# A change to a kernel

A Trainium2 kernel in raw Bass. Each change is traced through the code before it is run; then its result is given, and at the end why.

## The inputs

The reference program's inputs, by name, type and shape:

~~~text
x: float32 [128, 128, 128]
adj: float32 [128, 128]
L0_gnn_Wg0: float32 [128, 128]
L0_gnn_bg0: float32 [128]
L0_gnn_Wg1: float32 [128, 128]
L0_gnn_bg1: float32 [128]
L0_gnn_Wih: float32 [4, 512, 128]
L0_gnn_Whh: float32 [4, 512, 128]
L0_gnn_bih: float32 [4, 512]
L0_gnn_bhh: float32 [4, 512]
L1_gnn_W: float32 [128, 384]
L2_gnn_W1: float32 [256, 128]
L2_gnn_b1: float32 [256]
L2_gnn_g1: float32 [256]
L2_gnn_be1: float32 [256]
L2_gnn_W2: float32 [128, 256]
L2_gnn_b2: float32 [128]
L2_gnn_g2: float32 [128]
L2_gnn_be2: float32 [128]
L3_gnn_W: float32 [3, 128, 128]
L3_gnn_bias: float32 [128]
~~~

## The kernel

This version passes the check below. Parts that the changes do not touch are left out, as marked.

~~~python
from contextlib import ExitStack
import concourse.bass as bass
from concourse import mybir
ALU = mybir.AluOpType
ACT = mybir.ActivationFunctionType
AX = mybir.AxisListType
F32 = mybir.dt.float32
F32R = mybir.dt.float32r
BF16 = mybir.dt.bfloat16
P = 128
EPS = 1e-5
MASKED = -1e30
# ... lines 13 to 15 left out
HALF = LC // 2
GB = 4
GC = GB * P
HEADS = 4
DH = P // HEADS
SKIPS = 4
I, F, G, O = range(4)
SP_ORDER = """
# ... lines 24 to 26 left out
PE_ORDER = """
# ... lines 28 to 83 left out
DVE_ORDER = """
# ... lines 85 to 136 left out
POOL_ORDER = """
# ... lines 138 to 161 left out
def wait_if(eng, sem, value):
    if not (isinstance(value, int) and value <= 0):
        eng.wait_ge(sem, value)
def gnn_stack(nc, x_sbd, adj, adjT, Wg0, bg0, Wg1, bg1, WihT, WhhT, bih, bhh, Wqkv, W1T, b1, g1, be1,
# ... lines 166 to 169 left out
    STEPS = lstm_steps()
# ... lines 171 to 178 left out
    def cycles(order, do):
        for at, (what, n, unit) in enumerate(order):
            do(at, what, n, unit, unit % LANES, unit // LANES)
    def groups(eng, order, do, pairs=2):
        for head in range(2 * pairs):
            for what, part, late in order:
                if head >= late:
                    do(what, part, head - late, (head - late) % 2)
        with eng.Fori(pairs, GROUPS // 2) as i:
            for head in range(2):
                for what, part, late in order:
                    do(what, part, i * 2 + (head - late), (head - late) % 2)
        for head in range(GROUPS, GROUPS + max(late for _, _, late in order)):
            for what, part, late in order:
                if late > head - GROUPS:
                    do(what, part, head - late, (head - late) % 2)
# ... lines 195 to 208 left out
    with ctx:
        def sb(name, cols, dt=F32):
            return ctx.enter_context(nc.sbuf_tensor(name, [P, cols], dt))
        def sem(name):
            return ctx.enter_context(nc.semaphore(name))
        def lane_sems(name):
            return [sem(f"{name}_{s}") for s in range(LANES)]
        banks = ctx.enter_context(nc.psum_tensor("banks", [P, 8, 512], F32))
        xs_all = sb("x_all", B * P)
        consts = sb("consts", 1024)
# ... lines 219 to 226 stand in the diff
            def __init__(self, whole, at=0):
                self.whole, self.at = whole, at
            def take(self, cols):
                self.at += cols
                assert self.at <= self.whole.shape[1], (self.at, self.whole.shape)
                return self.whole[:, self.at - cols:self.at]
        def pair(pool, cols):
            return (pool.take(cols), pool.take(cols))
        def cut(hl, a, b):
            return (hl[0][:, a:b], hl[1][:, a:b])
# ... lines 237 to 244 left out
        small = [c.take(6 * LB + 6 * LB) for _ in range(LANES)]
        maxes = c.take(GB * HEADS)
# ... lines 247 to 253 stand in the diff
        order = list(range(1, LANES)) + [0]
        mid_h = {lane: (pair(r, LC), pair(r, LC)) for lane in order}
# ... lines 256 to 258 left out
        wih_r = pair(r, SKIPS * 4 * P)
        whh_r = pair(r, (SKIPS - 1) * 4 * P)
# ... lines 261 to 263 left out
        f = Area(early.enter_context(nc.sbuf_tensor("early_scratch", [P, LANES * 9 * HALF], F32)))
# ... lines 265 to 267 left out
        gate_f = [[g[:, j * HALF:(j + 1) * HALF] for j in range(4)] for g in gate_all]
        cell_f = [f.take(HALF) for _ in range(LANES)]
# ... lines 270 to 307 stand in the diff
        vals = [fm.take(GB * HEADS * DH) for _ in range(2)]
        attT = fm.take(GC)
        rden, sums = fm.take(GB * HEADS), [fm.take(GB * HEADS) for _ in range(2)]
        y_f, x2_f = fm.take(GC), fm.take(GC)
        mid.close()
        f3 = Area(sb("late_scratch", 21 * GC))
# ... lines 314 to 324 left out
        mask_in, lstm_weights_hi = sem("mask_in"), sem("lstm_weights_hi")
        late_weights_in = sem("late_weights_in")
# ... lines 327 to 347 left out
        def mm3(pe, out, wt, mv, start=True, stop=True):
            pe.matmul(out, wt[0], mv[0], start=start, stop=False)
            pe.matmul(out, wt[1], mv[0], start=False, stop=False)
            return pe.matmul(out, wt[0], mv[1], start=False, stop=stop)
        def each_batch(ap):
            return ap.unsqueeze(1).broadcast_to([P, LB // 2, P])
        def f32(ap):
            return ap.bitcast(F32)
# ... lines 356 to 363 left out
        def turned(ap):
# ... lines 365 to 390 left out
        def ln_statistics(dve, y, s, nb, work, base, done, negate=False):
# ... lines 392 to 397 left out
            nc.vector.scalar_tensor_tensor(out=m2, in0=st[:, :, 2], scalar=P * EPS, in1=st[:, :, 5],
                                           op0=ALU.add, op1=ALU.add).then_inc(work, 1)
            dve.wait_ge(work, base + 2)
            nc.vector.scalar_tensor_tensor(out=q, in0=d, scalar=0.25, in1=d, op0=ALU.mult, op1=ALU.mult)
            nc.vector.scalar_tensor_tensor(out=mean, in0=d, scalar=-0.5 if negate else 0.5, in1=st[:, :, 4],
                                           op0=ALU.mult, op1=ALU.subtract if negate else ALU.add).then_inc(work, 1)
            dve.wait_ge(work, base + 3)
            nc.vector.scalar_tensor_tensor(out=var, in0=m2, scalar=1.0 / P, in1=q,
                                           op0=ALU.mult, op1=ALU.add).then_inc(done, 1)
        def ln_moments(pool, s, nb, work, base, done):
# ... lines 408 to 410 left out
            nc.gpsimd.tensor_tensor(m2, st[:, :, 2], st[:, :, 5], ALU.add).then_inc(work, 1)
            pool.wait_ge(work, base + 2)
            nc.gpsimd.tensor_tensor(half, d, minus_half[:, 0:nb], ALU.mult)
            nc.gpsimd.tensor_scalar(m2, m2, 1.0 / P, EPS, ALU.mult, ALU.add).then_inc(work, 1)
            pool.wait_ge(work, base + 3)
            nc.gpsimd.tensor_tensor(q, half, half, ALU.mult)
            nc.gpsimd.tensor_tensor(mean, half, st[:, :, 4], ALU.subtract).then_inc(work, 1)
            pool.wait_ge(work, base + 4)
            nc.gpsimd.tensor_tensor(var, m2, q, ALU.add).then_inc(done, 1)
# ... lines 420 to 427 left out
        def ln_apply(dst, y, s, nb):
            _, (_, _, _, mean, _, rstd) = ln_cols(s, nb)
            for b in range(nb):
                ins = nc.vector.tensor_scalar(dst[:, b * P:(b + 1) * P], y[:, b * P:(b + 1) * P],
                                              mean[:, b:b + 1], rstd[:, b:b + 1], ALU.subtract, ALU.mult)
            return ins
        def late_cols(u):
# ... lines 435 to 441 stand in the diff
        prob_turned, probT_kept, attended = sem("prob_turned"), sem("probT_kept"), sem("attended")
        y_sums = sem("y_sums")
        att_kept, att_turned, inverted, summed = sem("att_kept"), sem("att_turned"), sem("inverted"), sem("summed")
        y_made = sem("y_made")
        att_work, var2, rstd2, x2_kept = sem("att_work"), sem("var2"), sem("rstd2"), sem("x2_kept")
        shift2 = sem("shift2")
        ATT_WORK = 4
        hat_work_done, hat_pow, hat_product, hat_turned = (sem("hat_work_done"), sem("hat_pow"),
# ... lines 450 to 456 stand in the diff
        aggb_hi, aggb_lo, w1b_sums, hid_kept = sem("aggb_hi"), sem("aggb_lo"), sem("w1b_sums"), sem("hid_kept")
# ... lines 458 to 475 left out
        def _(sp):
            def load(dst, src, sem=weights_in):
                sp.dma_start(dst, src).then_inc(sem, 16)
            def weights_behind(unit):
                if unit == 2:
                    load(raw["ih"], WihT, lstm_weights_in)
                    load(bias_parts[:, 0:SKIPS * 4], bih, lstm_weights_in)
# ... lines 483 to 489 stand in the diff
            load(raw["bg0"], bg0.unsqueeze(0).broadcast_to([P, P]))
            load(raw["bg1"], bg1.unsqueeze(0).broadcast_to([P, P]))
            ORDER = order_of(SP_ORDER)
            def do(at_event, what, n, unit, lane, rr):
                if what == "load":
# ... lines 495 to 501 left out
            for dst, src in ((raw2["w1"], W1T), (raw2["w2"], W2T), (raw2["w3"], W3), (nadj, adj), (nadjT, adjT)):
                sp.dma_start(dst, src).then_inc(late_weights_in, 16)
            sp.dma_start(out_bias, bias3.unsqueeze(1)).then_inc(late_weights_in, 16)
            for j, v in enumerate((b1, g1, be1)):
                sp.dma_start(bn_cols[:, 2 * j:2 * j + 2], v).then_inc(late_weights_in, 16)
            for j, v in enumerate((b2, g2, be2)):
                sp.dma_start(bn_cols[:, 6 + j:7 + j], v.unsqueeze(1)).then_inc(late_weights_in, 16)
            def rows(g):
                return slice(g * GB, g * GB + GB) if isinstance(g, int) else bass.ds(g * GB, GB)
            def put_away(g):
                sp.wait_ge(x2_kept, g + 1)
                sp.dma_start(x2_away[:, rows(g), :], by_batch(x2_f, GB)).then_inc(x2_stored, 16)
# ... lines 514 to 535 left out
        LATE = 5 + 1 + 6
        @block.gpsimd
        def _(pool):
            nc.gpsimd.memset(ident, 0.0).then_inc(ident_zero, 1)
            nc.gpsimd.memset(minus_half, -0.5).then_inc(pow_ready, 1)
            nc.gpsimd.memset(ones_sq, 1.0).then_inc(ones_made, 1)
# ... lines 542 to 546 left out
            for n, (name, (hi, lo)) in enumerate(splits):
                pool.wait_ge(weights_hi, n + 1)
                nc.gpsimd.tensor_tensor(lo, raw[name], f32(hi), ALU.subtract).then_inc(weights_lo, 1)
            pool.wait_ge(pow_ready, 1)
            ORDER = order_of(POOL_ORDER)
            def do(at_event, what, n, unit, lane, rr):
# ... lines 553 to 560 left out
            do_unit = do
            def last_unit():
                cycles(ORDER[-1:], do_unit)
            def mix_masks():
                pool.wait_ge(late_weights_in, 16 * LATE)
                for k, (comp, sign) in enumerate(((ALU.is_equal, 1), (ALU.is_gt, 1), (ALU.is_gt, -1))):
                    nc.gpsimd.affine_select(out=raw2["adjk"][:, k * P:(k + 1) * P], in_=nadjT, compare_op=comp, fill=0.0,
                                            base=0, pattern=[[-sign, P]], channel_multiplier=sign).then_inc(adjk_made, 1)
            def do(what, part, g, place):
                if what == "copy":
# ... lines 571 to 577 left out
                    wait_if(pool, x_turned, g)
                    nc.gpsimd.tensor_copy(xg, xcols(g)).then_inc(xg_copied, 1)
# ... lines 580 to 586 left out
                if what == "padd":
                    pool.wait_ge(y_made, g + 1)
                    nc.gpsimd.tensor_tensor(y_f, y_f, xcols(g), ALU.add).then_inc(y_sums, 1)
                if what == "rstd":
                    ln_moments(pool, 0, GB, att_work, g * ATT_WORK, var2)
                    pool.wait_ge(var2, g + 1)
                    ln_rstd(0, GB).then_inc(rstd2, 1)
# ... lines 594 to 602 stand in the diff
                  .then_inc(hat_pow, 1)
            def split_late_weights():
# ... lines 605 to 611 stand in the diff
            pool.wait_ge(bn_var, 2)
            nc.gpsimd.tensor_tensor(bn_work[:, 8:9], bn_work[:, 6:7], minus_half[:, 0:1], ALU.pow)\
              .then_inc(bn_rstd, 1)
            def do(what, part, g, place):
                pool.wait_ge(late_var, g + 1)
                wait_if(pool, out_ready, g - 5)
                wait_if(pool, x3_kept, min(g - 1, GROUPS) if isinstance(g, int) else g - 1)
                _, _, _, mean, var, rstd = late_cols(place % 2)
# ... lines 620 to 626 left out
                else:
                    nc.gpsimd.tensor_tensor(shift_cols[:, (place % 2) * GB:(place % 2) * GB + GB],
                                            mean[:, GB:2 * GB], rstd[:, GB:2 * GB], ALU.mult).then_inc(shift4, 1)
# ... lines 630 to 637 left out
        def _(act):
            def copy(dst, src):
                return nc.scalar.activation(dst, src, ACT.Copy)
            act.wait_ge(weights_in, 16 * NCONV)
            for name, (hi, _) in splits:
                copy(hi, raw[name]).then_inc(weights_hi, 1)
            act.wait_ge(rows_zero, 1)
            for row in (0, 32, 64):
                copy(bias0_rows[row:row + 1, :], raw["bg0"][row:row + 1, :]).then_inc(rows_hi, 1)
            copy(bias1_rows, raw["bg1"]).then_inc(rows_hi, 1)
            act.wait_ge(rowsum_product, 1)
# ... lines 649 to 656 stand in the diff
            def do(at_event, what, n, unit, lane, rr):
                if what == "split":
                    act.wait_ge(x_loaded[lane], rr * 16 + 16)
                    copy(x_r[lane][0], x_in[lane]).then_inc(x_hi[lane], 1)
                if what == "gcn":
                    for half in range(2):
                        cols = slice(half * HALF, (half + 1) * HALF)
# ... lines 664 to 666 left out
                        if n == 0 or n == 2:
                            copy(mid_r[lane][0][:, cols], sums).then_inc(gcn_hi[lane], 1)
                        elif n == 1:
                            nc.scalar.activation(h_r[lane][0][:, cols], sums, ACT.Relu).then_inc(gcn_hi[lane], 1)
# ... lines 671 to 673 left out
                if what == "gates":
                    step = STEPS[n]
                    cols = step_cols(step)
# ... lines 677 to 687 left out
                if what == "tanh":
                    cols = step_cols(STEPS[n])
                    act.wait_ge(cells[lane], rr * NSTEP + n + 1)
                    nc.scalar.activation(gate_f[lane][G][:, 0:cols], cell_f[lane][:, 0:cols], ACT.Tanh)\
                      .then_inc(cell_tanh[lane], 1)
            def with_weights(at_event, what, n, unit, lane, rr):
                do(at_event, what, n, unit, lane, rr)
                if (what, n, unit) in CHUNK_BEHIND:
                    weights_high(CHUNK_BEHIND[(what, n, unit)])
            cycles(ORDER, with_weights)
# ... lines 698 to 708 stand in the diff
                    act.wait_ge(k_sums, g + 1)
                    wait_if(act, scores, g)
                    copy(k_f, home("keys")).then_inc(k_kept, 1)
                if what == "queries":
                    act.wait_ge(q_sums, g + 1)
                    wait_if(act, scores, g)
                    nc.scalar.activation(q_f, home("queries"), ACT.Copy, scale=DH ** -0.5).then_inc(q_kept, 1)
                if what == "values":
                    act.wait_ge(v_sums, g + 1)
                    wait_if(act, attended, (g - 1) * GB)
                    copy(vals[place], home("values")).then_inc(v_kept, 1)
# ... lines 720 to 722 left out
                if what == "probT":
                    act.wait_ge(prob_turned, g * GB + part + 1)
                    wait_if(act, attended, (g - 1) * GB + part + 1)
                    copy(probT[part], home("probT", part)).then_inc(probT_kept, 1)
                if what == "att":
                    act.wait_ge(attended, g * GB + GB)
                    wait_if(act, att_turned, g)
# ... lines 730 to 754 stand in the diff
                for m in range(2):
                    act.wait_ge(w1b_sums, g * 2 + m + 1)
# ... lines 757 to 759 left out
            def second_sums(i, u):
                g = i * 2 + u
                act.wait_ge(w2_sums, g + 1)
                copy(xcols(g), banks[:, 4 + u, :]).then_inc(z_kept, 1)
# ... lines 764 to 776 left out
            def do(what, part, g, place):
# ... lines 778 to 781 left out
                if what == "mixed":
# ... lines 783 to 785 left out
                    copy(mix_f[place % 2][:, at:at + 3 * P], banks[:, 2 + part, 0:3 * P]).then_inc(mixes_kept, 1)
# ... lines 787 to 790 left out
                if what == "norm":
                    act.wait_ge(shift4, g + 5)
                    wait_if(act, out_stored[place % 2], (g - place % 2) * 8)
                    _, _, _, _, _, rstd = late_cols(place % 2)
# ... lines 795 to 800 left out
            late_groups(act, [("norm", 0, 6), ("sums", 0, 4), ("scaled", 0, 0), ("mixed", 0, 3), ("mixed", 1, 3), ("mixed", 2, 3),
                              ("mixed", 3, 3)], do)
        @block.vector
        def _(dve):
            def bias_rows():
# ... lines 806 to 809 left out
                for row, rows, whole in ((64, bias0_rows, raw["bg0"]), (32, bias1_rows, raw["bg1"]),
                                         (32, rowsum_rows, bank(0, 3)[:, 0:P])):
                    nc.vector.tensor_tensor(rows[row:row + 1, :], whole[row:row + 1, :], f32(rows[row:row + 1, :]),
                                            ALU.subtract).then_inc(rows_made, 1)
# ... lines 814 to 822 left out
                    nc.vector.tensor_scalar(mask[:, b * P:(b + 1) * P], raw["adj"], 0.0, MASKED,
                                            ALU.is_equal, ALU.mult)
# ... lines 825 to 829 left out
            ORDER = order_of(DVE_ORDER)
            def do(at_event, what, n, unit, lane, rr):
# ... lines 832 to 835 left out
                if what == "gcn":
                    for half in range(2):
                        cols = slice(half * HALF, (half + 1) * HALF)
# ... lines 839 to 841 left out
                        if n == 0 or n == 2:
                            nc.vector.tensor_tensor(mid_r[lane][1][:, cols], sums, f32(mid_r[lane][0][:, cols]),
                                                    ALU.subtract).then_inc(gcn_lo[lane], 1)
                        elif n == 1:
                            nc.vector.scalar_tensor_tensor(out=h_r[lane][1][:, cols], in0=sums, scalar=0.0,
                                                           in1=f32(h_r[lane][0][:, cols]), op0=ALU.max,
                                                           op1=ALU.subtract).then_inc(gcn_lo[lane], 1)
                        else:
                            nc.vector.scalar_tensor_tensor(out=time_major(h_r[lane][1][:, cols]),
                                                           in0=turned(sums), scalar=0.0,
                                                           in1=f32(time_major(h_r[lane][0][:, cols])), op0=ALU.max,
                                                           op1=ALU.subtract).then_inc(gcn_lo[lane], 1)
                if what == "cell":
                    step = STEPS[n]
                    p, t, _, _, gates = step
                    cols = step_cols(step)
# ... lines 858 to 861 left out
                    if t == 0:
                        nc.vector.tensor_tensor(cell, gi, gg, ALU.mult).then_inc(cells[lane], 1)
                    else:
# ... lines 865 to 867 left out
                        nc.vector.tensor_tensor(cell, gf, cell, ALU.mult).then_inc(cell_parts[lane], 1)
                        dve.wait_ge(cell_parts[lane], later + 1)
                        nc.vector.tensor_tensor(cell, cell, gi, ALU.add).then_inc(cells[lane], 1)
                if what == "hidden":
                    step = STEPS[n]
                    p, t, _, _, gates = step
# ... lines 874 to 878 left out
                    nc.vector.tensor_tensor(view(src), like_windows(gate_f[lane][O], step),
                                            like_windows(gate_f[lane][G], step), ALU.mult).then_inc(states[lane], 1)
# ... lines 881 to 885 left out
                if what == "residual":
                    for half in range(2):
                        cols = slice(half * HALF, (half + 1) * HALF)
# ... lines 889 to 898 left out
            def with_weights(at_event, what, n, unit, lane, rr):
                do(at_event, what, n, unit, lane, rr)
                what = "gates" if what == "low" else what
                if (what, n, unit) in CHUNK_BEHIND:
                    weights_low(CHUNK_BEHIND[(what, n, unit)])
                if (what, n, unit) == ("gcn", 1, 1):
# ... lines 905 to 912 stand in the diff
                nc.vector.tensor_tensor(nadj, nadj, ident, ALU.add)
                nc.vector.tensor_tensor(nadjT, nadjT, ident, ALU.add).then_inc(hat_work_done, 1)
                dve.wait_ge(hat_work_done, 1)
                nc.vector.tensor_reduce(out=hat_work[:, 0:1], in_=nadj, axis=AX.X, op=ALU.add)
                nc.vector.tensor_reduce(out=hat_work[:, 1:2], in_=nadjT, axis=AX.X, op=ALU.add)
                nc.vector.tensor_tensor(diag, nadj, ident, ALU.mult).then_inc(hat_work_done, 1)
                dve.wait_ge(hat_work_done, 2)
                nc.vector.tensor_reduce(out=hat_work[:, 2:3], in_=diag, axis=AX.X, op=ALU.add)
                nc.vector.tensor_tensor(hat_work[:, 3:4], hat_work[:, 0:1], hat_work[:, 1:2], ALU.add)\
                  .then_inc(hat_work_done, 1)
                dve.wait_ge(hat_work_done, 3)
                nc.vector.tensor_tensor(hat_work[:, 4:5], hat_work[:, 3:4], hat_work[:, 2:3], ALU.subtract)\
                  .then_inc(hat_work_done, 1)
            def hat_scaled():
                dve.wait_ge(hat_pow, 1)
                nc.vector.tensor_scalar(diag, ident, hat_work[:, 5:6], None, ALU.mult).then_inc(hat_work_done, 1)
                nc.vector.tensor_scalar(nadjT, nadjT, hat_work[:, 5:6], None, ALU.mult).then_inc(hat_work_done, 1)
# ... lines 930 to 943 stand in the diff
                    largest = maxes[:, part * n:(part + 1) * n].rearrange("q (h b) -> q h b", h=HEADS)
                    nc.vector.tensor_reduce(out=largest, in_=score, axis=AX.X, op=ALU.max).then_inc(row_max, 1)
                    dve.wait_ge(row_max, g * 2 + part + 1)
                    wait_if(dve, prob_turned, (g - 1) * GB + 2 * part + 2)
                    nc.vector.tensor_tensor(heads_of(prob[part]), score,
                                            largest.unsqueeze(3).broadcast_to([P, HEADS, GB // 2, P]),
                                            ALU.subtract).then_inc(shifted, 1)
                    if isinstance(g, int) and g == 0 and part == 1:
                        hat_sums()
                if what == "sum":
                    dve.wait_ge(exps, g * 2 + part + 1)
                    wait_if(dve, y_made, g - 1)
# ... lines 956 to 966 stand in the diff
                    dve.wait_ge(att_turned, g + 1)
                    wait_if(dve, x2_kept, g)
                    parts = [ap.rearrange("q (n d) -> q n d", d=DH) for ap in (y_f, home("back"))]
                    nc.vector.tensor_tensor(parts[0], parts[1], rden.unsqueeze(2).broadcast_to([P, GB * HEADS, DH]),
                                            ALU.mult).then_inc(y_made, 1)
                if what == "stats":
                    if isinstance(g, int) and g == 0:
# ... lines 974 to 977 left out
                if what == "agg_low":
                    dve.wait_ge(agg_kept, g + 1)
                    nc.vector.tensor_tensor(agg_r[place][1], home("aggregate"), f32(agg_r[place][0]), ALU.subtract)\
                      .then_inc(agg_lo, 1)
                if what == "stats_of":
                    dve.wait_ge(w1_sums, g * 2 + part + 1)
# ... lines 984 to 991 stand in the diff
                ins = nc.vector.bn_aggr(bn_work[:, 2 * m:2 * m + 2], bn1_v[:, m, :, :].rearrange("q g k -> q (g k)"))
# ... lines 993 to 995 left out
            nc.vector.tensor_tensor(bn_work[:, 4:6], mv[:, :, 0], bn_cols[:, 0:2], ALU.add).then_inc(bn_work_done, 1)
            nc.vector.tensor_scalar(bn_work[:, 6:8], mv[:, :, 1], EPS, None, ALU.add).then_inc(bn_var, 1)
# ... lines 998 to 1009 left out
            def agg_parts(i, u):
# ... lines 1011 to 1014 left out
                nc.vector.tensor_tensor(agg_r[u][1], xcols(g), f32(agg_r[u][0]), ALU.subtract).then_inc(aggb_lo, 1)
# ... lines 1016 to 1040 left out
            nc.vector.tensor_scalar(bn_work[:, 6:7], bn_work[:, 1:2], EPS, None, ALU.add).then_inc(bn_var, 1)
# ... lines 1042 to 1049 left out
            nc.vector.scalar_tensor_tensor(out=bn_work[:, 14:15], in0=bn_work[:, 12:13], scalar=bn_work[:, 10:11],
                                           in1=bn_cols[:, 8:9], op0=ALU.mult, op1=ALU.add).then_inc(bn_work_done, 1)
# ... lines 1052 to 1092 left out
            def norm_third(g, place):
                _, _, _, mean, _, rstd = late_cols(place % 2)
# ... lines 1095 to 1121 left out
        def _(pe):
# ... lines 1123 to 1138 left out
            ORDER = order_of(PE_ORDER)
            def do(at_event, what, n, unit, lane, rr):
# ... lines 1141 to 1166 left out
                if what == "lstm":
                    step = STEPS[n]
                    p, t, _, _, gates = step
# ... lines 1170 to 1197 left out
                            ins = pe.transpose(bank(banks_of, half)[:, b * P:(b + 1) * P], state, ident)
                        ins.then_inc(h_turned[lane], 1)
# ... lines 1200 to 1210 stand in the diff
                at = [v[0:2] for v in ATTENTION].index((what, part))
                behind = ATTENTION[at][2]
                for _ in range(10 * len(ATTENTION)):
                    at -= 1
                    if at < 0:
                        at, behind = at + len(ATTENTION), behind - 1
# ... lines 1217 to 1225 left out
            def do(what, part, g, place):
                if what in ("turn", "keys", "queries", "values", "probT", "back", "aggregate", "first") \
                        or (what, part) == ("attend", 0):
                    bank_free(what, part, g)
                if what == "turn":
                    pe.wait_ge(xg_copied, g + 1)
                    for b in range(GB):
# ... lines 1233 to 1248 stand in the diff
                        banks_free(len(ORDER) + 1)
                    wait_if(pe, shifted, g * 2)
                    for h in range(HEADS):
                        pe.matmul(banks[:, h, :], ident_bf[:, :], mask[:, :], start=True, stop=False)
                    pe.wait_ge(k_kept, g + 1)
                    pe.wait_ge(q_kept, g + 1)
                    for b in range(GB):
                        for h in range(HEADS):
                            rows, cols = slice(h * DH, (h + 1) * DH), slice(b * P, (b + 1) * P)
                            ins = pe.matmul(banks[:, h, cols], q_f[rows, cols], k_f[rows, cols], start=False,
                                            stop=b == GB - 1)
                    ins.then_inc(scores, 1)
                if what == "probT":
                    pe.wait_ge(exps, g * 2 + part // 2 + 1)
                    for h in range(HEADS):
# ... lines 1264 to 1275 stand in the diff
                    for h in range(HEADS):
                        rows, of = slice(h * DH, (h + 1) * DH), (part * HEADS + h) * DH
                        ins = pe.matmul(banks[rows, HOME[(what, part)], part * P:(part + 1) * P],
                                        vals[place][:, of:of + DH], probT[part][:, h * P:(h + 1) * P],
                                        start=True, stop=True)
                    ins.then_inc(attended, 1)
                if what == "back":
                    pe.wait_ge(att_kept, g + 1)
                    for b in range(GB):
# ... lines 1285 to 1297 stand in the diff
            pe.wait_ge(bn1_done, 2 * GROUPS)
            def first_again(i, u):
                g = i * 2 + u
                pe.wait_ge(aggb_lo, g + 1)
                for m in range(2):
                    wait_if(pe, hid_kept, (g - 2) * 2 + m + 1)
                    mm3(pe, banks[:, 2 * u + m, :], cut(w1_r, m * P, (m + 1) * P), agg_r[u]).then_inc(w1b_sums, 1)
# ... lines 1305 to 1328 left out
            def do(what, part, g, place):
# ... lines 1330 to 1392 left out
~~~

## The check

Each version is built for the chip and then run in the instruction-level simulator with its race detector on. The run must end, and the outputs must be finite and agree with the reference within bounds. A version can fail by a data race, a semaphore race, a deadlock, NaN or inf, wrong values, a read of memory that it has not written, or a refusal by the build. The simulator fills memory that was never written with NaN and refuses most reads of bytes that still belong to an earlier tile. The race detector takes semaphore waits and drains, with what follows from them, as order. Queue order serves between TensorE's matmuls and transposes, except in the row-tile case below; on another engine it does not order a compute instruction's write after an earlier compute instruction's read, whatever the distance. It also counts as data races, when nothing orders them, two engines on one PSUM bank and 32-partition quadrant, reads included; two matmuls from different row tiles of one tiling mode into one bank and quadrant; and two Pool instructions in which different Q7 cores both read or both write the same 16 partitions, the cores being counted from each operand's start partition. A wait on an engine's compute instruction covers its earlier compute instructions. Most reads of SBUF or PSUM bytes last written under another tensor's name are refused, padding included.

## Change 1, to the kernel above

~~~diff
--- before.py
+++ after.py
@@ -219,8 +219,8 @@
         mask = sb("mask", GC, BF16)
         ident_bf = sb("ident_bf", P, BF16)
         HOME = {("aggregate", 0): 4, ("attend", 0): 7, ("attend", 1): 7, ("attend", 2): 7, ("attend", 3): 7,
-                ("back", 0): 7, ("first", 0): 6, ("first", 1): 5, ("keys", 0): 4, ("probT", 0): 5, ("probT", 1): 6,
-                ("probT", 2): 6, ("probT", 3): 5, ("queries", 0): 6, ("turn", 0): 7, ("values", 0): 4}
+                ("back", 0): 7, ("first", 0): 5, ("first", 1): 5, ("keys", 0): 6, ("probT", 0): 6, ("probT", 1): 6,
+                ("probT", 2): 6, ("probT", 3): 6, ("queries", 0): 5, ("turn", 0): 4, ("values", 0): 5}
         def home(what, part=0):
             return banks[:, HOME[(what, part)], :]
         class Area:
@@ -247,7 +247,7 @@
         shift_cols = c.take(2 * GB)
         hat_work = c.take(8)
         ones_sq = c.take(P)
-        wqkv_r = pair(Area(sb("wqkv_rounded", 2 * 3 * P, F32R)), 3 * P)
+        wqkv = sb("wqkv", 3 * P)[:, :]
         early = ExitStack()
         r = Area(early.enter_context(nc.sbuf_tensor("early_rounded", [P, LANES * 4 * LC + 2 * (7 * 4 + 3) * P + 4 * P],
                                                     F32R)))
@@ -270,38 +270,34 @@
         hs_f = [g[O] for g in gate_f]
         w = Area(xs_all)
         raw = {"ih": w.take(SKIPS * 4 * P), "hh": w.take((SKIPS - 1) * 4 * P), "g0": w.take(P), "g1": w.take(P),
-               "adjT": w.take(P), "qkv": w.take(3 * P), "adj": w.take(P), "bg0": w.take(P),
+               "adjT": w.take(P), "adj": w.take(P), "bg0": w.take(P),
                "bg1": w.take(P)}
         splits = [("adjT", adjT_r), ("g0", wg0_r), ("g1", wg1_r)]
         G4 = 4 * P
         CHUNKS = [("ih", wih_r, 0), ("ih", wih_r, 1), ("hh", whh_r, 0), ("ih", wih_r, 2), ("hh", whh_r, 1),
-                  ("ih", wih_r, 3), ("hh", whh_r, 2), ("qkv", wqkv_r, 0)]
+                  ("ih", wih_r, 3), ("hh", whh_r, 2)]
         CHUNK_BEHIND = {event: n for n, event in enumerate((
-            ("gcn", 1, 0), ("gcn", 1, 1), ("gcn", 2, 0), ("gcn", 3, 0), ("gcn", 2, 1), ("gcn", 3, 1),
-            ("gates", 1, 0), ("gates", 0, 1)))}
+            ("gcn", 1, 0), ("gcn", 1, 1), ("gcn", 2, 0), ("gcn", 3, 0), ("gcn", 2, 1), ("gcn", 3, 1), ("gates",
+            1, 0)))}
         def chunk(n):
             name, (hi, lo), k = CHUNKS[n]
-            cols = slice(0, 3 * P) if name == "qkv" else slice(k * G4, (k + 1) * G4)
+            cols = slice(k * G4, (k + 1) * G4)
             return raw[name][:, cols], hi[:, cols], lo[:, cols]
         early.close()
-        kept_r = Area(sb("kept_rounded", 6 * GC + 2 * 3 * P, F32R))
+        kept_r = Area(sb("kept_rounded", 4 * GC + 2 * 2 * P, F32R))
         w1_r = pair(kept_r, 2 * P)
-        hatT_r = pair(kept_r, P)
         assert kept_r.whole.shape[1] + 14 * P <= (LANES - 1) * 4 * LC
         kept = Area(sb("kept_scratch", 14 * P + GROUPS * 18))
         raw2 = {"w1": kept.take(2 * P), "w2": kept.take(2 * P), "w3": kept.take(3 * P), "hatT": kept.take(P),
                 "adjk": kept.take(3 * P)}
         nadj, nadjT, diag = kept.take(P), kept.take(P), kept.take(P)
-        splits2 = [("w1", w1_r), ("hatT", hatT_r)]
+        splits2 = [("w1", w1_r)]
         bn1_stats = kept.take(GROUPS * 2 * 6)
         bn2_stats = kept.take(GROUPS * 6)
-        x2_r = pair(kept_r, GC)
         agg_r = [pair(kept_r, GC) for _ in range(2)]
         mid = ExitStack()
-        rm = Area(mid.enter_context(nc.sbuf_tensor("attention_rounded", [P, 2 * GC], F32R)))
-        xT_r = pair(rm, GC)
-        fm = Area(mid.enter_context(nc.sbuf_tensor("attention_scratch", [P, 17 * GC], F32)))
-        xg = fm.take(GC)
+        fm = Area(mid.enter_context(nc.sbuf_tensor("attention_scratch", [P, 18 * GC], F32)))
+        xg, xT_f = fm.take(GC), fm.take(GC)
         q_f, k_f = fm.take(GC), fm.take(GC)
         prob = [fm.take(2 * HEADS * P) for _ in range(2)]
         probT = [fm.take(HEADS * P) for _ in range(GB)]
@@ -435,7 +431,7 @@
             t = late_small[:, u * 24 * GB:(u + 1) * 24 * GB]
             st = t[:, 0:12 * GB].rearrange("q (b k) -> q b k", k=6)
             return [st] + [t[:, (12 + 2 * j) * GB:(14 + 2 * j) * GB] for j in range(5)]
-        xg_copied, x_turned, xT_hi, xT_lo = sem("xg_copied"), sem("x_turned"), sem("xT_hi"), sem("xT_lo")
+        xg_copied, x_turned, xT_kept = sem("xg_copied"), sem("x_turned"), sem("xT_kept")
         k_sums, k_kept, q_sums, q_kept = sem("k_sums"), sem("k_kept"), sem("q_sums"), sem("q_kept")
         v_sums, v_kept = sem("v_sums"), sem("v_kept")
         scores, row_max, shifted, exps = sem("scores"), sem("row_max"), sem("shifted"), sem("exps")
@@ -450,7 +446,7 @@
                                                            sem("hat_product"), sem("hat_turned"))
         adjk_made = sem("adjk_made")
         late_hi, late_lo = sem("late_hi"), sem("late_lo")
-        x2_hi, x2_lo, agg_sums, agg_kept, agg_hi, agg_lo = (sem("x2_hi"), sem("x2_lo"), sem("agg_sums"),
+        agg_sums, agg_kept, agg_hi, agg_lo = (sem("agg_sums"),
                                                             sem("agg_kept"), sem("agg_hi"), sem("agg_lo"))
         w1_sums, bn1_done = sem("w1_sums"), sem("bn1_done")
         bn_work_done, bn_var, bn_rstd = sem("bn_work_done"), sem("bn_var"), sem("bn_rstd")
@@ -483,7 +479,7 @@
                     load(bias_parts[:, SKIPS * 4:2 * SKIPS * 4], bhh, lstm_weights_in)
                     load(raw["hh"], WhhT, lstm_weights_in)
                     load(raw["adj"], adj, mask_in)
-                    load(raw["qkv"], Wqkv, mask_in)
+                    load(wqkv, Wqkv, mask_in)
             load(raw["adjT"], adjT)
             load(raw["g0"], Wg0)
             load(raw["g1"], Wg1)
@@ -594,9 +590,6 @@
                     pool.wait_ge(rstd2, g + 1)
                     _, (_, _, _, mean, _, rstd) = ln_cols(0, GB)
                     nc.gpsimd.tensor_tensor(shift_cols[:, 0:GB], mean, rstd, ALU.mult).then_inc(shift2, 1)
-                if what == "x2_low":
-                    pool.wait_ge(x2_hi, g + 1)
-                    nc.gpsimd.tensor_tensor(x2_r[1], x2_f, f32(x2_r[0]), ALU.subtract).then_inc(x2_lo, 1)
             def prepare():
                 pool.wait_ge(hat_work_done, 4)
                 nc.gpsimd.tensor_tensor(hat_work[:, 5:6], hat_work[:, 4:5], minus_half[:, 0:1], ALU.pow)\
@@ -605,7 +598,7 @@
                 for n, (name, (hi, lo)) in enumerate(splits2):
                     pool.wait_ge(late_hi, n + 1)
                     nc.gpsimd.tensor_tensor(lo, raw2[name], f32(hi), ALU.subtract).then_inc(late_lo, 1)
-            groups(pool, [("rstd", 0, 4), ("copy", 0, 0), ("x2_low", 0, 4), ("padd", 0, 3)], do, pairs=4)
+            groups(pool, [("copy", 0, 0), ("rstd", 0, 4), ("padd", 0, 3)], do, pairs=4)
             pool.wait_ge(bn_var, 1)
             nc.gpsimd.tensor_tensor(bn_work[:, 8:10], bn_work[:, 6:8], minus_half[:, 0:2], ALU.pow)\
               .then_inc(bn_rstd, 1)
@@ -649,8 +642,6 @@
             copy(rowsum_rows, bank(0, 3)[:, 0:P]).then_inc(rows_hi, 1)
             def weights_high(n):
                 act.wait_ge(lstm_weights_in, 16 * NLSTM)
-                if CHUNKS[n][0] == "qkv":
-                    act.wait_ge(mask_in, 16 * 2)
                 whole, hi, _ = chunk(n)
                 copy(hi, whole).then_inc(lstm_weights_hi, 1)
             ORDER = order_of(ACT_ORDER)
@@ -698,11 +689,12 @@
             def do(what, part, g, place):
                 if what == "turned":
                     act.wait_ge(x_turned, g + 1)
+                    wait_if(act, k_sums, g)
+                    wait_if(act, q_sums, g)
                     wait_if(act, v_sums, g)
-                    copy(xT_r[0], home("turn")).then_inc(xT_hi, 1)
+                    copy(xT_f, home("turn")).then_inc(xT_kept, 1)
                     if isinstance(g, int) and g == 3:
-                        act.wait_ge(adjk_made, 3)
-                        act.wait_ge(hat_turned, 1)
+                        act.wait_ge(late_weights_in, 16 * LATE)
                         for name, (hi, _) in splits2:
                             copy(hi, raw2[name]).then_inc(late_hi, 1)
                 if what == "keys":
@@ -730,25 +722,21 @@
                     copy(attT, home("attend", 0)).then_inc(att_kept, 1)
                 if what == "norm":
                     act.wait_ge(shift2, g + 1)
-                    wait_if(act, x2_lo, g)
+                    wait_if(act, agg_sums, g)
                     wait_if(act, x2_stored, g * 16)
                     _, (_, _, _, _, _, rstd) = ln_cols(0, GB)
                     for b in range(GB):
                         ins = nc.scalar.activation(x2_f[:, b * P:(b + 1) * P], y_f[:, b * P:(b + 1) * P], ACT.Identity,
                                                    bias=shift_cols[:, b:b + 1], scale=rstd[:, b:b + 1])
                     ins.then_inc(x2_kept, 1)
-                if what == "round":
-                    act.wait_ge(x2_kept, g + 1)
-                    wait_if(act, agg_sums, g)
-                    copy(x2_r[0], x2_f).then_inc(x2_hi, 1)
                 if what == "aggregated":
                     act.wait_ge(agg_sums, g + 1)
                     wait_if(act, w1_sums, (g - 1) * 2)
                     copy(agg_r[place][0], home("aggregate")).then_inc(agg_hi, 1)
                     copy(xcols(g), home("aggregate")).then_inc(agg_kept, 1)
-            groups(act, [("norm", 0, 4), ("att", 0, 3), ("keys", 0, 1), ("round", 0, 4), ("exp", 0, 2),
-            ("queries", 0, 1), ("values", 0, 1), ("turned", 0, 0), ("probT", 0, 2), ("probT", 1, 2),
-            ("aggregated", 0, 4), ("exp", 1, 2), ("probT", 2, 2), ("probT", 3, 2)], do, pairs=4)
+            groups(act, [("norm", 0, 4), ("queries", 0, 1), ("keys", 0, 1), ("exp", 0, 2), ("values", 0, 1),
+            ("turned", 0, 0), ("probT", 0, 2), ("exp", 1, 2), ("probT", 1, 2), ("aggregated", 0, 4),
+            ("probT", 2, 2), ("probT", 3, 2), ("att", 0, 2)], do, pairs=4)
             act.wait_ge(bn_work_done, 6)
             def hidden(i, u):
                 g = i * 2 + u
@@ -905,8 +893,7 @@
                     gate_bias()
                 if (what, n, unit) == ("gates", 2, 0):
                     mask_parts()
-            cycles(ORDER[:-1], with_weights)
-            do_unit = do
+            cycles(ORDER, with_weights)
             def hat_sums():
                 dve.wait_ge(late_weights_in, 16 * LATE)
                 dve.wait_ge(adjk_made, 3)
@@ -930,14 +917,12 @@
             def hat_made():
                 dve.wait_ge(hat_work_done, 6)
                 dve.wait_ge(hat_product, 1)
-                nc.vector.tensor_tensor(raw2["hatT"], nadjT, home("turn")[:, 0:P], ALU.mult).then_inc(hat_turned, 1)
+                nc.vector.tensor_tensor(raw2["hatT"], nadjT, home("attend")[:, 0:P], ALU.mult).then_inc(hat_turned, 1)
             def do(what, part, g, place):
-                if what == "turned":
-                    dve.wait_ge(xT_hi, g + 1)
-                    nc.vector.tensor_tensor(xT_r[1], home("turn"), f32(xT_r[0]), ALU.subtract).then_inc(xT_lo, 1)
-                    if isinstance(g, int) and g == 0:
-                        cycles(ORDER[-1:], do_unit)
                 if what == "soft":
+                    if isinstance(g, int) and g == 1 and part == 0:
+                        hat_scaled()
+                        hat_made()
                     dve.wait_ge(scores, g + 1)
                     score = banks[:, 0:HEADS, part * 2 * P:(part + 1) * 2 * P].rearrange("q h (b j) -> q h b j", b=GB // 2)
                     n = GB // 2 * HEADS
@@ -956,11 +941,7 @@
                     n = GB // 2 * HEADS
                     nc.vector.tensor_reduce(out=sums[place][:, part * n:(part + 1) * n].rearrange("q (b h) -> q h b", h=HEADS),
                                             in_=heads_of(prob[part]), axis=AX.X, op=ALU.add).then_inc(summed, 1)
-                    if isinstance(g, int) and g == 0 and part == 1:
-                        hat_scaled()
                 if what == "add":
-                    if isinstance(g, int) and g == 0:
-                        hat_made()
                     dve.wait_ge(summed, g * 2 + 2)
                     nc.vector.reciprocal(rden, sums[place]).then_inc(inverted, 1)
                     dve.wait_ge(inverted, g + 1)
@@ -984,8 +965,8 @@
                     at = part * GROUPS * 6 + g * 6
                     dst = bn1_stats[:, at:at + 6] if isinstance(at, int) else bn1_stats[:, bass.ds(at, 6)]
                     nc.vector.bn_stats(dst, home("first", part)).then_inc(bn1_done, 1)
-            groups(dve, [("sum", 0, 2), ("stats_of", 0, 5), ("turned", 0, 0), ("agg_low", 0, 4), ("sum", 1, 2),
-            ("soft", 0, 1), ("stats_of", 1, 5), ("add", 0, 2), ("soft", 1, 1), ("stats", 0, 2)], do, pairs=4)
+            groups(dve, [("sum", 1, 1), ("soft", 0, 0), ("soft", 1, 0), ("add", 0, 1), ("stats_of", 0, 3),
+            ("stats", 0, 1), ("sum", 0, 0), ("agg_low", 0, 2), ("stats_of", 1, 3)], do, pairs=4)
             bn1_v = bn1_stats.rearrange("q (m g k) -> q m g k", m=2, k=6)
             dve.wait_ge(bn1_done, 2 * GROUPS)
             for m in range(2):
@@ -1200,11 +1181,11 @@
             cycles(ORDER, do)
             pe.wait_ge(ones_made, 1)
             banks_free(len(ORDER))
-            ATTENTION = [("keys", 0, 1), ("attend", 0, 3), ("attend", 1, 3), ("attend", 2, 3), ("attend", 3, 3),
-            ("first", 1, 6), ("queries", 0, 1), ("back", 0, 3), ("values", 0, 1), ("turn", 0, 0),
-            ("probT", 0, 2), ("probT", 1, 2), ("aggregate", 0, 4), ("first", 0, 5), ("scores", 0, 1),
-            ("probT", 2, 2), ("probT", 3, 2)]
-            DRAINED = {"turn": (xT_lo, 1), "keys": (k_kept, 1), "aggregate": (agg_lo, 1), "queries": (q_kept, 1),
+            ATTENTION = [("first", 1, 6), ("probT", 3, 3), ("attend", 2, 3), ("scores", 0, 2), ("attend", 3, 3),
+            ("keys", 0, 1), ("queries", 0, 1), ("back", 0, 3), ("values", 0, 1), ("turn", 0, 0),
+            ("probT", 0, 2), ("first", 0, 5), ("probT", 1, 2), ("aggregate", 0, 4), ("attend", 0, 2),
+            ("probT", 2, 2), ("attend", 1, 2)]
+            DRAINED = {"turn": (xT_kept, 1), "keys": (k_kept, 1), "aggregate": (agg_lo, 1), "queries": (q_kept, 1),
                        "values": (v_kept, 1), "back": (y_made, 1), "probT": (probT_kept, GB), "first": (bn1_done, 2),
                        "attend": (att_kept, 1)}
             def bank_free(what, part, g):
@@ -1233,16 +1214,16 @@
                         ins = pe.transpose(home(what)[:, b * P:(b + 1) * P], xg[:, b * P:(b + 1) * P], ident)
                     ins.then_inc(x_turned, 1)
                 if what == "keys":
-                    pe.wait_ge(xT_lo, g + 1)
-                    mm3(pe, home(what), cut(wqkv_r, P, 2 * P), xT_r).then_inc(k_sums, 1)
+                    pe.wait_ge(xT_kept, g + 1)
+                    pe.matmul(home(what), wqkv[:, P:2 * P], xT_f, start=True, stop=True).then_inc(k_sums, 1)
                 if what == "queries":
-                    pe.wait_ge(xT_lo, g + 1)
-                    mm3(pe, home(what), cut(wqkv_r, 0, P), xT_r).then_inc(q_sums, 1)
+                    pe.wait_ge(xT_kept, g + 1)
+                    pe.matmul(home(what), wqkv[:, 0:P], xT_f, start=True, stop=True).then_inc(q_sums, 1)
                 if what == "values":
-                    pe.wait_ge(xT_lo, g + 1)
+                    pe.wait_ge(xT_kept, g + 1)
                     for b in range(GB):
-                        ins = mm3(pe, home(what)[:, b * P:(b + 1) * P], cut(xT_r, b * P, (b + 1) * P),
-                                  cut(wqkv_r, 2 * P, 3 * P))
+                        ins = pe.matmul(home(what)[:, b * P:(b + 1) * P], xT_f[:, b * P:(b + 1) * P], wqkv[:, 2 * P:3 * P],
+                                        start=True, stop=True)
                     ins.then_inc(v_sums, 1)
                 if what == "scores":
                     if isinstance(g, int) and g == 0:
@@ -1264,12 +1245,10 @@
                         ins = pe.transpose(home(what, part)[:, h * P:(h + 1) * P],
                                            heads_of(prob[part // 2])[:, h, part % 2, :], ident)
                     ins.then_inc(prob_turned, 1)
-                    if isinstance(g, int) and g == 0 and part == GB - 1:
-                        pe.wait_ge(xT_lo, 3)
-                        pe.wait_ge(hat_work_done, 6)
-                        pe.matmul(home("turn")[:, 0:P], ones_sq, diag, start=True, stop=True).then_inc(hat_product, 1)
                 if what == "attend":
                     if isinstance(g, int) and g == 0 and part == 0:
+                        pe.wait_ge(hat_work_done, 6)
+                        pe.matmul(home(what)[:, 0:P], ones_sq, diag, start=True, stop=True).then_inc(hat_product, 1)
                         pe.wait_ge(hat_turned, 1)
                     pe.wait_ge(v_kept, g + 1)
                     pe.wait_ge(probT_kept, g * GB + part + 1)
@@ -1285,13 +1264,14 @@
                         ins = pe.transpose(home(what)[:, b * P:(b + 1) * P], attT[:, b * P:(b + 1) * P], ident)
                     ins.then_inc(att_turned, 1)
                 if what == "aggregate":
+                    pe.wait_ge(x2_kept, g + 1)
+                    for b in range(GB):
+                        ins = pe.matmul(home(what)[:, b * P:(b + 1) * P], x2_f[:, b * P:(b + 1) * P], raw2["hatT"],
+                                        start=True, stop=True)
+                    ins.then_inc(agg_sums, 1)
+                if what == "first":
                     if isinstance(g, int) and g == 0:
                         pe.wait_ge(late_lo, len(splits2))
-                    pe.wait_ge(x2_lo, g + 1)
-                    for b in range(GB):
-                        ins = mm3(pe, home(what)[:, b * P:(b + 1) * P], cut(x2_r, b * P, (b + 1) * P), hatT_r)
-                    ins.then_inc(agg_sums, 1)
-                if what == "first":
                     pe.wait_ge(agg_lo, g + 1)
                     mm3(pe, home(what, part), cut(w1_r, part * P, (part + 1) * P), agg_r[place]).then_inc(w1_sums, 1)
             groups(pe, ATTENTION, do, pairs=4)
~~~

### Trace

1. The hunks, in order.
   - HOME: first 0 moves to bank 5, keys to 6, queries and values to 5, turn to 4, and all probT to 6. Attend and back stay in 7, aggregate in 4.
   - `wqkv` becomes a plain F32 tensor. The qkv entry leaves `raw` and the chunks, so adj, bg0 and bg1 shift down 3P in `x_all`.
   - `kept_rounded` shrinks and loses hatT_r and x2_r. `attention_scratch` becomes 18*GC with `xT_f`.
   - Semaphores xT_hi, xT_lo, x2_hi and x2_lo go; `xT_kept` comes.
   - SP loads `wqkv` under `mask_in`.
   - Pool loses x2_low and puts copy before rstd.
   - ACT loses the qkv wait and "round", and has new waits and order.
   - DVE runs its whole ORDER at once, and the hat work moves.
   - PE has a new ATTENTION order, fp32 projections and aggregate, and the hat product inside attend 0.

2. Space. `kept_rounded` holds w1_r (2*256) plus agg_r (2*2*512) = 2560 columns, and 4*512+512 = 2560. `attention_scratch` holds xg, xT_f, q_f, k_f (4 GC), prob (4), probT (4), vals (2), attT (1), y_f and x2_f (2): 17 GC, plus rden and sums at 16+32 columns, inside 18 GC. Each overlay total falls, and the assertion on `kept_r` gets easier.

3. Does shifting `kept_scratch` and `xg` down hit live early data? They slide 1280 columns lower, still inside the area the assertion keeps to the lanes other than lane 0 for the kept part. The SP and Pool waits guarding it are left out. ACT's write of w1_r hi comes after `x_turned` 4, which follows all PE work of the first phase. No printed line opens a conflict.

4. `wqkv`: who writes it before PE reads? `load(wqkv, Wqkv, mask_in)` does. ACT's `act.wait_ge(mask_in, 16 * 2)` is gone and PE waits only `xT_kept`. DVE's `mask_parts()` runs behind ("gates", 2, 0) and reads `raw["adj"]`, loaded under the same semaphore. Its wait line is left out; two DMAs share that count, so only 32 proves either. PE passes `banks_free(len(ORDER))` after much later DVE work, so a DVE wait of 32 carries over. This rests on an unseen line, but adj itself needs the same count.

5. Operands. Queries, keys and values take F32 weights and F32 `xT_f`; aggregate takes F32 `x2_f` and `raw2["hatT"]`. These match in dtype, sit in SBUF, and output at most 512 columns, one bank as the Trainium skill's PSUM page requires. Each uses start and stop True, and each such matmul writes its own columns, so a cleared has_written bit loses no partial sum.

6. Hat chain: can it deadlock?
   - DVE head 0 does soft 0, soft 1 (hat_sums to count 4) and sum 0 of g=0. Head 1 does sum 1 of g=0, then soft(0,1), where `hat_scaled()` waits hat_pow and `hat_made()` waits hat_product.
   - PE head 2 does scores 0, keys 1, queries 1, values 1, turn 2, probT 0 and 1 of g=0, then attend 0, which waits `hat_work_done` 6.
   - Sum 1 of g=0 needs exps 2. ACT head 2 has exp 0, values 1, turned 2, probT 0, exp 1, and these need PE only as far as probT 0. So count 6 arrives, the product goes to bank 7, DVE reads it and hat_turned releases PE.
   - Pool's `prepare` call site is left out. The old product at probT 3 of g=0 was also behind turn 2 and before turn 3, so the bound on Pool's copies is unchanged.

7. ACT at head 2 ends with att of g=0, waiting attended 4. PE attends 2 and 3 of g=0 stand at head 3, indices 2 and 4. Before them stand probT 3 (needs probT_kept 3, copied before att) and scores 1 (needs shifted 2, k_kept 2, q_kept 2, all earlier). The cycle does not exist.

8. A middle trip, group g.
   - PE head g+3: attend 3 g, keys g+2, queries g+2, back g. Queries in bank 5 follow first 1 of g-3, drained by stats_of(1, g-3) at DVE head g. That needs sum 0 g and agg_low g-2, fed by PE and ACT head g+2.
   - DVE add g needs `x2_kept` g: norm g-1 opens ACT head g+3. It needs Pool rstd g-1, at Pool head g+3 after copy g+3, which needs turn g+2.
   - Attend 0 of g+1 needs y_made g+1, which follows back g, already issued.
   - First 0 of g-2 at PE head g+3 needs agg_lo g-1, from DVE head g, before stats_of(1, g-3). It also needs v_kept of g+2, behind exp 0 of g+1 and soft(0,g+1). That soft needs scores g+1 (index 3) and stats_of(1, g-3) finished (first 1 at index 0). All precede.
   - Turn g at head g follows aggregate g-5, whose agg_low is at DVE head g-3; that closes too.

9. The first trips of bank 5: queries 1 overwrites values 0. `xT_kept` 2 comes from turned 1, issued on ACT after values 0, and a wait covers that engine's earlier instructions. For queries 1 over values 0 the bank is safe even where bank_free's hidden lines say less.

10. First use of bank 5 before `banks_free(len(ORDER) + 1)`: queries 0 comes before scores 0, where the old order used bank 5 only after. Banks 4, 6 and 7 were used that early already, and scores take 0 to 3. The definition of banks_free is left out; a 0-3 / 4-7 division fits both, leaving a small doubt.

11. DVE write after own read.
    - soft(0,g) writes `prob[0]` after sum(0,g-1) read it, with add's summed wait now later. `dve.wait_ge(row_max, g * 2 + part + 1)` waits on a DVE instruction issued after both sums, so it covers them.
    - `maxes` is covered through scores, which waited shifted.
    - `rden` is covered because stats g-1 waited y_sums, after Pool waited y_made.

12. Single buffers.
    - `xT_f`: turned g waits k_sums, q_sums and v_sums of g.
    - `x2_f`: norm g waits agg_sums g and x2_stored.
    - agg_r: aggregated waits w1_sums (g-1)*2, two groups back, matching `place`.
    - w1_r low half: first 0 waits `late_lo` of len(splits2) = 1, and first 1 of g=0 comes later.
    - w1 high half: ACT now waits all 12 late loads directly.
    - hatT: PE waited hat_turned before any aggregate.

13. DVE's last unit now runs before attention. If it needs Pool's last_unit, Pool reaches copies 0 to 2 through turns 0 and 1, which wait on no DVE attention work. The old order likewise had to run it before DVE's soft of group 0. The weight chunks are 7 against 7 events, so each event indexes a chunk. The moved adj and bias columns of `raw` are read early in the first phase.

14. Nothing certain or likely was found. The riskiest new access is PE's direct read of `wqkv`, held by DVE's mask wait and banks_free; next is the hat product in bank 7, closed by `pe.wait_ge(hat_turned, 1)`. The remaining doubts lie in left-out waits. The forecast is a pass.

Verdict before the run: it passes the check (chance of passing: 79 in 100).

### Result

The version passed the check.

## Why change 1 passed

A near version deadlocked:

~~~text
DeadlockException: Deadlock detected!
simulate(): machine quiescent with 21 timeline(s) still parked — deadlock:
  core 0 I-107: parked on SemWait { wait: SyncWait { sync_type: semaphore, id: 199, ant_name: Some("x2_kept"), wait_mode: sem_ge_imm, wait_value: Some(1), wait_reg: None }, receive_overhead_ns: 0 }
  core 0 I-12650: parked on SemWait { wait: SyncWait { sync_type: semaphore, id: 204, ant_name: Some("hat_turned"), wait_mode: sem_ge_imm, wait_value: Some(1), wait_reg: None }, receive_overhead_ns: 12 }
[cut]
~~~

From that version to this one (the hunks that bear on the fault; 3 others are left out):

~~~diff
--- before.py
+++ after.py
@@ -921,4 +921,7 @@
             def do(what, part, g, place):
                 if what == "soft":
+                    if isinstance(g, int) and g == 1 and part == 0:
+                        hat_scaled()
+                        hat_made()
                     dve.wait_ge(scores, g + 1)
                     score = banks[:, 0:HEADS, part * 2 * P:(part + 1) * 2 * P].rearrange("q h (b j) -> q h b j", b=GB // 2)
@@ -939,9 +942,5 @@
                     nc.vector.tensor_reduce(out=sums[place][:, part * n:(part + 1) * n].rearrange("q (b h) -> q h b", h=HEADS),
                                             in_=heads_of(prob[part]), axis=AX.X, op=ALU.add).then_inc(summed, 1)
-                    if isinstance(g, int) and g == 0 and part == 1:
-                        hat_scaled()
                 if what == "add":
-                    if isinstance(g, int) and g == 0:
-                        hat_made()
                     dve.wait_ge(summed, g * 2 + 2)
                     nc.vector.reciprocal(rden, sums[place]).then_inc(inverted, 1)
@@ -967,6 +966,6 @@
                     dst = bn1_stats[:, at:at + 6] if isinstance(at, int) else bn1_stats[:, bass.ds(at, 6)]
                     nc.vector.bn_stats(dst, home("first", part)).then_inc(bn1_done, 1)
-            groups(dve, [("stats_of", 1, 4), ("soft", 0, 0), ("add", 0, 1), ("soft", 1, 0), ("sum", 0, 0),
-            ("stats_of", 0, 3), ("stats", 0, 1), ("agg_low", 0, 2), ("sum", 1, 0)], do, pairs=4)
+            groups(dve, [("sum", 1, 1), ("soft", 0, 0), ("soft", 1, 0), ("add", 0, 1), ("stats_of", 0, 3),
+            ("stats", 0, 1), ("sum", 0, 0), ("agg_low", 0, 2), ("stats_of", 1, 3)], do, pairs=4)
             bn1_v = bn1_stats.rearrange("q (m g k) -> q m g k", m=2, k=6)
             dve.wait_ge(bn1_done, 2 * GROUPS)
@@ -1183,8 +1182,8 @@
             pe.wait_ge(ones_made, 1)
             banks_free(len(ORDER))
-            ATTENTION = [("scores", 0, 2), ("back", 0, 3), ("keys", 0, 1), ("queries", 0, 1), ("values", 0, 1),
-            ("turn", 0, 0), ("probT", 0, 2), ("first", 0, 5), ("probT", 1, 2), ("aggregate", 0, 4),
-            ("attend", 0, 2), ("attend", 1, 2), ("probT", 2, 2), ("first", 1, 5), ("probT", 3, 2),
-            ("attend", 2, 2), ("attend", 3, 2)]
+            ATTENTION = [("first", 1, 6), ("probT", 3, 3), ("attend", 2, 3), ("scores", 0, 2), ("attend", 3, 3),
+            ("keys", 0, 1), ("queries", 0, 1), ("back", 0, 3), ("values", 0, 1), ("turn", 0, 0),
+            ("probT", 0, 2), ("first", 0, 5), ("probT", 1, 2), ("aggregate", 0, 4), ("attend", 0, 2),
+            ("probT", 2, 2), ("attend", 1, 2)]
             DRAINED = {"turn": (xT_kept, 1), "keys": (k_kept, 1), "aggregate": (agg_lo, 1), "queries": (q_kept, 1),
                        "values": (v_kept, 1), "back": (y_made, 1), "probT": (probT_kept, GB), "first": (bn1_done, 2),
~~~

The easiest break is the hat handshake at attend 0 of group 0. PE issues the product and then stops at `pe.wait_ge(hat_turned, 1)`. PE's queue reaches scores 1 only afterwards: attend 0 is late 2, so it falls at head 2, while scores 1 falls at head 3. DVE must therefore run `hat_made()` before it waits for scores 2.

The code does this in soft of group 1, part 0: `hat_scaled()` and `hat_made()` stand before `dve.wait_ge(scores, g + 1)`. They need hat_work_done 6, Pool's hat_pow and PE's hat_product, none of which waits for scores 1.

In the near version `hat_made()` stood in add of group 0, which DVE reached at head 1 only after soft(0,1) had waited for scores 2. PE was held at hat_turned with scores 1 behind it, so the cycle closed. The message shows I-12650 parked on `hat_turned` at 1. I-107 on `x2_kept` at 1 is likely SP's `put_away(0)`, a victim.

The earlier passing kernel also had soft(0,1) before add 0, but there scores was late 1 and attend late 3, so scores 1 preceded attend 0. The deciding rule comes from the code: each queue's program order plus its semaphore waits.

On a chip. No chip run of this version is shown, and a pass in the simulator leaves that open.

The trace in hindsight. The forecast was right. Step 6 decided it: it places `hat_scaled()` and `hat_made()` at soft(0,1) and shows that what they need arrives while PE stands at attend 0.

Step 3 is false in one number: "They slide 1280 columns lower" holds for `kept_scratch` (3840 − 2560), but `xg` also loses the 2*GC of `attention_rounded`, so relative to the early area it moves 2304.

Steps 4, 10 and 13 rested partly on left-out waits, the body of `banks_free` and unseen call sites. Step 11's claim that stats waited y_sums lies in left-out lines too. The pass settles those doubts for the simulator only.

To carry over. When reordering moves a one-off handshake between two queues, check that the replying queue issues its reply before any wait that only work behind the asking queue's own wait can meet.
